# Filling the query stack for the split-precision score matmuls on the Activation engine (stack_q)

A Trainium2 kernel in raw Bass, reviewed for correctness before it was run.

## The reference

~~~python
import numpy as np
import jax
import jax.numpy as jnp
def _softmax(x, axis=-1):
    return jax.nn.softmax(x, axis=axis)
def _gelu(x):
    return jax.nn.gelu(x, approximate=True)
def _silu(x):
    return jax.nn.silu(x)
def _sigmoid(x):
    return jax.nn.sigmoid(x)
def _layernorm(x, axis=-1, eps=1e-05):
    m = jnp.mean(x, axis=axis, keepdims=True)
    v = jnp.var(x, axis=axis, keepdims=True)
    return (x - m) / jnp.sqrt(v + eps)
def _scatter_add(tgt, idx, src, axis=0):
    return tgt.at[idx].add(src)
def _segment_sum(src, seg, n):
    return jax.ops.segment_sum(src, seg, n)
kernel_name = 'mk_xattn_seq_d2_seqx_r2_1d3305'
def setup_inputs(seed: int=0):
    np.random.seed(seed)
    _w = jnp.asarray
    def _rec_inputs():
        import jax
        import jax.numpy as jnp
        _rk = jax.random.key(seed)
        x = -0.0003929 + 0.9999 * jax.random.normal(jax.random.fold_in(_rk, 1), (16, 512, 512), jnp.float32)
        _lenS = 512 - jax.random.randint(jax.random.fold_in(_rk, 7), (16,), 0, max(1, 512 // 4) + 1, jnp.int32)
        _lenS2 = 120 - jax.random.randint(jax.random.fold_in(_rk, 8), (16,), 0, max(1, 120 // 4) + 1, jnp.int32)
        _ctx_1024P = jax.random.normal(jax.random.fold_in(_rk, 11), (16, 16, 512), jnp.float32)
        _ctx_1024c = jax.random.dirichlet(jax.random.fold_in(_rk, 511), 0.3 * jnp.ones((16,), jnp.float32), (16, 120))
        _ctx_1024t = jnp.einsum('bsk,bkd->bsd', _ctx_1024c, _ctx_1024P)
        _ctx_1024t = _ctx_1024t * jax.lax.rsqrt(jnp.mean(jnp.square(_ctx_1024t)) + 1e-12) * 0.953939
        ctx_1024 = 2.81802e-05 + 1.00001 * (_ctx_1024t + 0.3 * jax.random.normal(jax.random.fold_in(_rk, 611), (16, 120, 512), jnp.float32))
        return (x, ctx_1024)
    x, ctx_1024 = _rec_inputs()
    def _L0_xattn_setup():
        import jax, jax.numpy as jnp
        import numpy as np
        B, L, D = (32, 256, 512)
        H, DK, DV = (8, 16, 16)
        def _xavier(key, shape):
            fan_in, fan_out = (shape[0], shape[1])
            std = (2.0 / (fan_in + fan_out)) ** 0.5
            return std * jax.random.normal(key, shape, dtype=jnp.float32)
        key = jax.random.key(seed)
        ks = jax.random.split(key, 11)
        return {'Q': jax.random.normal(ks[0], (B, L, D), jnp.float32), 'K': jax.random.normal(ks[1], (B, L, D), jnp.float32), 'V': jax.random.normal(ks[2], (B, L, D), jnp.float32), 'W_q': _xavier(ks[3], (D, H * DK)), 'W_k': _xavier(ks[4], (D, H * DK)), 'W_v': _xavier(ks[5], (D, H * DV)), 'W_o': _xavier(ks[6], (H * DV, D)), 'w1': _xavier(ks[7], (D, D)), 'b1': jnp.zeros((D,), jnp.float32), 'w2': _xavier(ks[8], (D, D)), 'b2': jnp.zeros((D,), jnp.float32)}
    _L0_xattn_all = _L0_xattn_setup()
    _L0_xattn_in = {k: v for k, v in _L0_xattn_all.items() if k in ('W_q', 'W_k', 'W_v', 'W_o', 'w1', 'b1', 'w2', 'b2')}
    del _L0_xattn_all
    def _L1_xattn_setup():
        import jax, jax.numpy as jnp
        import numpy as np
        B, SR, SF, D = (8, 1024, 1024, 512)
        key = jax.random.key(seed)
        k1, k2 = jax.random.split(key)
        H_real = jax.random.normal(k1, (B, SR, D), dtype=jnp.float32)
        H_fake = jax.random.normal(k2, (B, SF, D), dtype=jnp.float32)
        return {'H_real': H_real, 'H_fake': H_fake}
    _L1_xattn_all = _L1_xattn_setup()
    _L1_xattn_in = {k: v for k, v in _L1_xattn_all.items() if k in ()}
    del _L1_xattn_all
    return {'x': x, 'ctx_1024': ctx_1024, 'L0_xattn_W_q': _L0_xattn_in['W_q'], 'L0_xattn_W_k': _L0_xattn_in['W_k'], 'L0_xattn_W_v': _L0_xattn_in['W_v'], 'L0_xattn_W_o': _L0_xattn_in['W_o'], 'L0_xattn_w1': _L0_xattn_in['w1'], 'L0_xattn_b1': _L0_xattn_in['b1'], 'L0_xattn_w2': _L0_xattn_in['w2'], 'L0_xattn_b2': _L0_xattn_in['b2']}
def reference(x, ctx_1024, L0_xattn_W_q, L0_xattn_W_k, L0_xattn_W_v, L0_xattn_W_o, L0_xattn_w1, L0_xattn_b1, L0_xattn_w2, L0_xattn_b2):
    import jax
    import jax.numpy as jnp
    def _L0_xattn_ref(Q, K, V, W_q, W_k, W_v, W_o, w1, b1, w2, b2):
        import jax, jax.numpy as jnp
        import numpy as np
        B, L, D = (32, 256, 512)
        H, DK, DV = (8, 16, 16)
        def _xavier(key, shape):
            fan_in, fan_out = (shape[0], shape[1])
            std = (2.0 / (fan_in + fan_out)) ** 0.5
            return std * jax.random.normal(key, shape, dtype=jnp.float32)
        b, lq, _ = Q.shape
        lk = K.shape[1]
        Qh = (Q @ W_q).reshape(b, lq, H, DK)
        Kh = (K @ W_k).reshape(b, lk, H, DK)
        Vh = (V @ W_v).reshape(b, lk, H, DV)
        scale = 1.0 / jnp.sqrt(jnp.float32(DK))
        scores = jnp.einsum('bqhd,bkhd->bhqk', Qh, Kh) * scale
        attn = jax.nn.softmax(scores, axis=-1)
        ctx = jnp.einsum('bhqk,bkhd->bqhd', attn, Vh).reshape(b, lq, H * DV)
        attn_out = ctx @ W_o
        X = Q + attn_out
        h = jax.nn.relu(X @ w1.T + b1)
        ffn_out = h @ w2.T + b2
        return ffn_out + X
    def _L1_xattn_ref(H_real, H_fake):
        import jax, jax.numpy as jnp
        import numpy as np
        B, SR, SF, D = (8, 1024, 1024, 512)
        scores = jnp.einsum('brd,bfd->brf', H_real, H_fake)
        weights = jax.nn.softmax(scores, axis=-1)
        context = jnp.einsum('brf,bfd->brd', weights, H_fake)
        return H_real + context
    x = _L0_xattn_ref(x, ctx_1024, ctx_1024, L0_xattn_W_q, L0_xattn_W_k, L0_xattn_W_v, L0_xattn_W_o, L0_xattn_w1, L0_xattn_b1, L0_xattn_w2, L0_xattn_b2)
    x = _L1_xattn_ref(x, ctx_1024)
    return x
_drawn_inputs = setup_inputs
def setup_inputs(seed=0):
    import zlib
    import numpy as np
    out = dict(_drawn_inputs(seed))
    spreads = {'L0_xattn_b1': (0.0, 0.1), 'L0_xattn_b2': (0.0, 0.1)}
    factors = {}
    for name, (base, spread) in spreads.items():
        noise = np.random.default_rng([zlib.crc32(name.encode()), seed]).standard_normal(out[name].shape)
        drawn = base * np.exp(spread * noise) if base else spread * noise
        out[name] = jnp.asarray(drawn.astype(out[name].dtype))
    for name, factor in factors.items():
        out[name] = (out[name] * factor).astype(out[name].dtype)
    return out
~~~

## The kernel before

This version failed with a data race:

~~~text
PsumBankConflict: PSUM bank conflict (core 0): DVE READ(odds) and the earlier Activation READ(odds) both use PSUM bank 7, partitions 0-31, and nothing orders them: the earlier instruction is Activation instruction #9 and engine DVE is only synchronized with Activation instructions through #7. Two engines may not access one 2048-byte PSUM bank within the same 32-partition quadrant at the same time, reads included and whether or not their bytes overlap (here partitions 0-31 on Activation and 0-31 on DVE): the bank is one single-ported RAM per partition and the hardware does not arbitrate. On trn2 the NEFF runs to completion and NRT reports TRAINIUM_NC_ERROR_TYPE_PSUM_COLLISION (NRT_EXEC_COMPLETED_WITH_ERR, code 1004), a colliding read can return corrupted data and a colliding Activation or DVE write is mostly dropped; measured for every pairing of a PE write, an Activation read or write and a DVE read or write in one block, clean across quadrants and across banks. Order the two with a semaphore wait, or put them on different banks. (neuron-cc's scheduler fences such pairs, in a pass concourse does not run; Tile serializes the accesses to each PSUM bank.)
Prior Instruction I-456 : ACT TensorCopy out=[dt.float32r@q_stack_set+131072:[[2048, 32], [1, 512]]] in=[dt.float32@odds_set:[[512, 32], [1, 512]]] 
[cut]
~~~

~~~python
import concourse.bass as bass
from concourse import mybir
from concourse.alu_op_type import AluOpType
from contextlib import ExitStack
BATCHES, QUERIES, DIM, KEYS = 16, 512, 512, 120
HEADS, HEAD_DIM = 8, 16
PART = 128
CHUNKS = DIM // PART
TILES = QUERIES // PART
PROJ = HEADS * HEAD_DIM
HALF = HEADS // 2
SCALE = HEAD_DIM ** -0.5
PAIRS = HEADS // 2
PAIR_ROWS = 2 * HEAD_DIM
HALVES = [slice(0, QUERIES // 2), slice(QUERIES // 2, QUERIES)]
SWAP_HEADS = [(r + HEAD_DIM) % PAIR_ROWS for r in range(PAIR_ROWS)]
STACK = 3 * PAIR_ROWS
STACK_MAX = STACK + HEADS
HEAD_ORDER = [0, 2, 4, 6, 1, 3, 5, 7]
def cross_attention_ffn_attention(nc, xT_d, ctx_d, ctxT_d, wq_d, wk_d, wv_d, wo_d, w1T_d, b1_d, w2T_d, b2_d,
                                  ident_d, pair_rows_d, max_rows_d, outT_d):
    fp32, fp32r = mybir.dt.float32, mybir.dt.float32r
    ACT, AX = mybir.ActivationFunctionType, mybir.AxisListType
    ADD, SUB, MULT = AluOpType.add, AluOpType.subtract, AluOpType.mult
    with ExitStack() as ctx:
        def sb(name, shape, dt=fp32):
            return ctx.enter_context(nc.sbuf_tensor(name, shape, dt))
        def bank(name):
            return ctx.enter_context(nc.psum_tensor(name, [PART, 512], fp32))
        def sem(name):
            return ctx.enter_context(nc.semaphore(name))
        def split(name, shape):
            return sb(name + "_hi", shape, fp32r), sb(name + "_lo", shape, fp32r)
        wk = sb("wk", [PART, CHUNKS, PROJ])
        wv = sb("wv", [PART, CHUNKS, PROJ])
        wq = sb("wq", [PART, CHUNKS, PROJ])
        wo = sb("wo", [PROJ, DIM])
        wq_hi, wq_lo = split("wq", [PART, CHUNKS, PROJ])
        wo_hi, wo_lo = split("wo", [PROJ, DIM])
        w1T_hi, w1T_lo = split("w1T", [PART, CHUNKS, DIM])
        w2T_hi, w2T_lo = split("w2T", [PART, CHUNKS, DIM])
        b1 = sb("b1", [PART, CHUNKS])
        b2 = sb("b2", [PART, CHUNKS])
        ident = sb("ident", [PART, PART])
        pair_rows = sb("pair_rows", [PART, 2])
        max_rows = sb("max_rows", [PART, HEADS])
        xT = [sb(f"xT{p}", [PART, CHUNKS, QUERIES]) for p in range(2)]
        early_keysT = sb("early_keysT", [PART, CHUNKS, KEYS])
        late_keysT = sb("late_keysT", [PART, CHUNKS, KEYS])
        keys = [sb(f"keys{p}", [KEYS, DIM]) for p in range(2)]
        xT_hi, xT_lo = split("xT", [PART, CHUNKS, QUERIES])
        keys_hi, keys_lo = split("keys", [KEYS, DIM])
        k_parts = sb("k_parts", [STACK, PAIRS, KEYS], fp32r)
        k_stack = sb("k_stack", [PART, HEADS, KEYS], fp32r)
        v_ones = sb("v_ones", [KEYS, HEADS, PAIR_ROWS])
        q_stack = sb("q_stack", [PART, PAIRS, QUERIES], fp32r)
        neg_max = sb("neg_max", [PART, TILES, STACK_MAX])
        probs = sb("probs", [KEYS, HEADS, QUERIES])
        even_numer = sb("even_numer", [PROJ, QUERIES])
        even_sum = sb("even_sum", [PROJ, QUERIES])
        swapped_sum = sb("swapped_sum", [PROJ, QUERIES])
        inv_sum = sb("inv_sum", [PROJ, QUERIES])
        attnT = sb("attnT", [PROJ, QUERIES])
        attnT_hi, attnT_lo = split("attnT", [PROJ, QUERIES])
        x1T = sb("x1T", [PART, CHUNKS, QUERIES])
        x1T_hi, x1T_lo = split("x1T", [PART, CHUNKS, QUERIES])
        hT = sb("hT", [PART, 2, QUERIES])
        hT_hi, hT_lo = split("hT", [PART, CHUNKS, QUERIES])
        x2T = sb("x2T", [PART, CHUNKS, QUERIES])
        late_neg_max = sb("late_neg_max", [PART, TILES])
        late_probs = sb("late_probs", [PART, TILES, KEYS])
        late_sum = sb("late_sum", [PART, TILES])
        late_inv = sb("late_inv", [PART, TILES])
        late_norm = sb("late_norm", [PART, TILES, KEYS])
        late_probsT_hi, late_probsT_lo = split("late_probsT", [KEYS, QUERIES])
        outT = sb("outT", [PART, CHUNKS, QUERIES])
        w1T, w2T = x2T, outT
        late = [bank(f"late{i}") for i in range(2)]
        early = [bank(f"early{i}") for i in range(4)]
        evens = bank("evens")
        odds = bank("odds")
        out_banks = [late[0], late[1], early[2], early[3]]
        masks_loaded = sem("masks_loaded")
        kv_weights_loaded = sem("kv_weights_loaded")
        wq_loaded = sem("wq_loaded")
        small_loaded = sem("small_loaded")
        ffn_loaded = sem("ffn_loaded")
        first_x_loaded = [sem(f"first_x_loaded{c}") for c in range(CHUNKS)]
        x_loaded = [sem(f"x_loaded{p}") for p in range(2)]
        early_keysT_loaded = sem("early_keysT_loaded")
        late_keysT_loaded = sem("late_keysT_loaded")
        keys_loaded = [sem(f"keys_loaded{p}") for p in range(2)]
        out_stored = sem("out_stored")
        ones_set = sem("ones_set")
        pool_ready = sem("pool_ready")
        dve_ready = sem("dve_ready")
        wq_split = sem("wq_split")
        wo_split = sem("wo_split")
        w1_split = sem("w1_split")
        w2_split = sem("w2_split")
        first_x_rounded = sem("first_x_rounded")
        x_rounded = sem("x_rounded")
        x_split = sem("x_split")
        k_mm = sem("k_mm")
        v_mm = sem("v_mm")
        k_rounded = sem("k_rounded")
        k_split = sem("k_split")
        v_copied = sem("v_copied")
        k_built = sem("k_built")
        q_mm = sem("q_mm")
        q_rounded = sem("q_rounded")
        q_split = sem("q_split")
        q_stacked = sem("q_stacked")
        rank_mm = sem("rank_mm")
        max_done = sem("max_done")
        maxT_mm = sem("maxT_mm")
        max_stacked = sem("max_stacked")
        score_mm = sem("score_mm")
        exp_done = sem("exp_done")
        pv_mm = sem("pv_mm")
        even_sum_done = sem("even_sum_done")
        even_numer_done = sem("even_numer_done")
        sum_swapped = sem("sum_swapped")
        numer_done = sem("numer_done")
        inv_swapped = sem("inv_swapped")
        inv_done = sem("inv_done")
        attn_done = sem("attn_done")
        attn_rounded = sem("attn_rounded")
        attn_split = sem("attn_split")
        wo_mm = sem("wo_mm")
        x1_done = sem("x1_done")
        x1_rounded = sem("x1_rounded")
        x1_split = sem("x1_split")
        up_mm = sem("up_mm")
        h_rounded = sem("h_rounded")
        h_split = sem("h_split")
        down_mm = sem("down_mm")
        x2_done = sem("x2_done")
        late_score_mm = sem("late_score_mm")
        late_max_done = sem("late_max_done")
        late_exp_done = sem("late_exp_done")
        late_inv_done = sem("late_inv_done")
        late_norm_done = sem("late_norm_done")
        late_T_mm = sem("late_T_mm")
        late_T_rounded = sem("late_T_rounded")
        late_T_split = sem("late_T_split")
        keys_rounded = sem("keys_rounded")
        keys_split = sem("keys_split")
        out_mm = sem("out_mm")
        out_done = sem("out_done")
        block = ctx.enter_context(nc.Block())
        def run_steps(engine, step):
            step(-1, 1, has_late=False)
            step(0, 0, first=True)
            with engine.Fori(0, BATCHES // 2 - 2) as pair:
                step(pair, 1)
                step(pair + 1, 0)
            step(BATCHES // 2 - 2, 1)
            step(BATCHES // 2 - 1, 0, has_next=False)
            step(BATCHES // 2 - 1, 1, has_early=False)
        @block.sync
        def _(sp):
            def load_x(b, p):
                sp.dma_start(xT[p][:, :, :], xT_d[bass.ds(b, 1)].rearrange("o p c q -> p (o c) q")).then_inc(x_loaded[p], 16)
            def load_early_keysT(b):
                sp.dma_start(early_keysT[:, :, :], ctxT_d[bass.ds(b, 1)].rearrange("o p c k -> p (o c) k")).then_inc(early_keysT_loaded, 16)
            def load_late_keysT(b):
                sp.dma_start(late_keysT[:, :, :], ctxT_d[bass.ds(b, 1)].rearrange("o p c k -> p (o c) k")).then_inc(late_keysT_loaded, 16)
            def load_keys(b, p):
                sp.dma_start(keys[p][:, :], ctx_d[bass.ds(b, 1)].rearrange("o k d -> k (o d)")).then_inc(keys_loaded[p], 16)
            sp.dma_start(wk[:, :, :], wk_d).then_inc(kv_weights_loaded, 16)
            load_early_keysT(0)
            sp.dma_start(wv[:, :, :], wv_d).then_inc(kv_weights_loaded, 16)
            sp.dma_start(wq[:, :, :], wq_d).then_inc(wq_loaded, 16)
            for c in range(CHUNKS):
                sp.dma_start(xT[0][:, c, :], xT_d[0, :, c, :]).then_inc(first_x_loaded[c], 16)
            sp.dma_start(pair_rows[:, :], pair_rows_d).then_inc(masks_loaded, 16)
            sp.dma_start(max_rows[:, :], max_rows_d).then_inc(masks_loaded, 16)
            sp.dma_start(ident[:, :], ident_d).then_inc(small_loaded, 16)
            sp.dma_start(wo[:, :], wo_d).then_inc(small_loaded, 16)
            sp.dma_start(b1[:, :], b1_d).then_inc(small_loaded, 16)
            sp.dma_start(b2[:, :], b2_d).then_inc(small_loaded, 16)
            load_x(1, 1)
            sp.dma_start(w1T[:, :, :], w1T_d).then_inc(ffn_loaded, 16)
            sp.wait_ge(v_mm, 1)
            load_early_keysT(1)
            load_late_keysT(0)
            sp.dma_start(w2T[:, :, :], w2T_d).then_inc(ffn_loaded, 16)
            load_keys(0, 0)
            load_keys(1, 1)
            def step(pair, p, loads=True, last=False):
                b = 2 * pair + p
                if loads:
                    sp.wait_ge(v_mm, b + 2)
                    load_early_keysT(b + 2)
                    sp.wait_ge(x1_done, CHUNKS * b + CHUNKS)
                    load_x(b + 2, p)
                if not last:
                    sp.wait_ge(late_score_mm, b + 1)
                    load_late_keysT(b + 1)
                for c in range(CHUNKS):
                    sp.wait_ge(out_done, CHUNKS * b + c + 1)
                    sp.dma_start(outT_d[bass.ds(b, 1), :, c, :].rearrange("o p q -> p (o q)"), outT[:, c, :]).then_inc(out_stored, 16)
                if loads:
                    load_keys(b + 2, p)
            step(0, 0)
            with sp.Fori(0, BATCHES // 2 - 2) as pair:
                step(pair, 1)
                step(pair + 1, 0)
            step(BATCHES // 2 - 2, 1)
            step(BATCHES // 2 - 1, 0, loads=False)
            step(BATCHES // 2 - 1, 1, loads=False, last=True)
            sp.wait_ge(out_stored, 16 * CHUNKS * BATCHES)
        @block.gpsimd
        def _(pool):
            nc.gpsimd.memset(v_ones[:, :, :], 1.0).then_inc(ones_set, 1)
            pool.wait_ge(masks_loaded, 32)
            nc.gpsimd.tensor_copy(k_stack[:, :, :], max_rows[:, :].unsqueeze(2).to_broadcast([PART, HEADS, KEYS])).then_inc(pool_ready, 1)
            pool.wait_ge(pool_ready, 1)
            def build_k(n):
                pool.wait_ge(k_split, n + 1)
                stack = k_stack[0:STACK, :, :].rearrange("r (pair odd) k -> r pair odd k", odd=2)
                for odd in range(2):
                    rows = pair_rows[0:STACK, odd:odd + 1].unsqueeze(2).to_broadcast([STACK, PAIRS, KEYS])
                    nc.gpsimd.tensor_tensor(stack[:, :, odd, :], k_parts[:, :, :].bitcast(fp32), rows, MULT).then_inc(k_built, 1)
                    pool.wait_ge(k_built, 2 * n + odd + 1)
            build_k(0)
            def split_x(n, p):
                pool.wait_ge(x_rounded, n)
                nc.gpsimd.tensor_tensor(xT_lo[:, :, :], xT[p][:, :, :], xT_hi[:, :, :].bitcast(fp32), SUB).then_inc(x_split, 1)
                pool.wait_ge(x_split, n + 1)
            def step(pair, p, has_late=True, has_early=True, first=False, has_next=True):
                b = 2 * pair + p
                a = b + 1
                if has_early and has_next:
                    split_x(a + 1, p)
                if not has_late:
                    pool.wait_ge(ffn_loaded, 32)
                    nc.gpsimd.tensor_copy(w2T_hi[:, :, :], w2T[:, :, :]).then_inc(w2_split, 1)
                    pool.wait_ge(w2_split, 1)
                    nc.gpsimd.tensor_tensor(w2T_lo[:, :, :], w2T[:, :, :], w2T_hi[:, :, :].bitcast(fp32), SUB).then_inc(w2_split, 1)
                    pool.wait_ge(w2_split, 2)
                if has_late:
                    pool.wait_ge(keys_rounded, b + 1)
                    nc.gpsimd.tensor_tensor(keys_lo[:, :], keys[p][:, :], keys_hi[:, :].bitcast(fp32), SUB).then_inc(keys_split, 1)
                    pool.wait_ge(keys_split, b + 1)
                if has_early:
                    for c in range(CHUNKS):
                        pool.wait_ge(x1_rounded, CHUNKS * a + c + 1)
                        nc.gpsimd.tensor_tensor(x1T_lo[:, c, :], x1T[:, c, :], x1T_hi[:, c, :].bitcast(fp32), SUB).then_inc(x1_split, 1)
                    pool.wait_ge(x1_split, CHUNKS * (a + 1))
                if has_early and has_next:
                    build_k(a + 1)
            run_steps(pool, step)
        @block.scalar
        def _(act):
            act.wait_ge(ones_set, 1)
            act.wait_ge(masks_loaded, 32)
            def round_k(n):
                act.wait_ge(k_mm, n + 1)
                for pair_ in range(PAIRS):
                    last = nc.scalar.copy(k_parts[0:PAIR_ROWS, pair_, :], evens[PAIR_ROWS * pair_:PAIR_ROWS * (pair_ + 1), 0:KEYS])
                last.then_inc(k_rounded, 1)
            def copy_v(n, first_batch=False):
                act.wait_ge(v_mm, n + 1)
                if not first_batch:
                    act.wait_ge(pv_mm, 2 * n)
                halves = early[0][0:KEYS, 0:PROJ].rearrange("k (pair odd d) -> k pair odd d", odd=2, d=HEAD_DIM)
                pairs = v_ones[:, :, :].rearrange("k (pair odd) c -> k pair odd c", odd=2)
                nc.scalar.copy(pairs[:, :, 0, 0:HEAD_DIM], halves[:, :, 0, :])
                nc.scalar.copy(pairs[:, :, 1, HEAD_DIM:2 * HEAD_DIM], halves[:, :, 1, :]).then_inc(v_copied, 1)
            def stack_q(n):
                act.wait_ge(q_mm, n + 1)
                for half in range(2):
                    for pair_ in range(2 * half, 2 * half + 2):
                        nc.scalar.copy(q_stack[0:PAIR_ROWS, pair_, :], odds[PAIR_ROWS * pair_:PAIR_ROWS * (pair_ + 1), :]).then_inc(q_rounded, 1)
                    for pair_ in range(2 * half, 2 * half + 2):
                        last = nc.scalar.copy(q_stack[2 * PAIR_ROWS:STACK, pair_, :], odds[PAIR_ROWS * pair_:PAIR_ROWS * (pair_ + 1), :])
                    last.then_inc(q_stacked, 1)
            round_k(0)
            copy_v(0, first_batch=True)
            stack_q(0)
            def step(pair, p, has_late=True, has_early=True, first=False, has_next=True):
                b = 2 * pair + p
                a = b + 1
                def relu(c):
                    act.wait_ge(up_mm, CHUNKS * b + c + 1)
                    if first and c == 0:
                        act.wait_ge(small_loaded, 16 * 4)
                    if c >= 2 or not first:
                        act.wait_ge(h_split, CHUNKS * b + c - 1)
                    nc.scalar.activation(hT[:, c % 2, :], late[c % 2][:, :], ACT.Relu, bias=b1[:, c:c + 1])
                    nc.scalar.activation(hT_hi[:, c, :], late[c % 2][:, :], ACT.Relu, bias=b1[:, c:c + 1]).then_inc(h_rounded, 1)
                def stack_maxima():
                    act.wait_ge(maxT_mm, a + 1)
                    for half in range(2):
                        nc.scalar.copy(q_stack[STACK:STACK_MAX, 2 * half:2 * half + 2, :],
                                       evens[STACK:STACK_MAX, :].unsqueeze(1).to_broadcast([HEADS, 2, QUERIES])).then_inc(max_stacked, 1)
                def exp(i):
                    act.wait_ge(score_mm, HEADS * a + i + 1)
                    nc.scalar.activation(probs[:, HEAD_ORDER[i], :], early[i % 4][0:KEYS, :], ACT.Exp, scale=SCALE).then_inc(exp_done, 1)
                def late_exps():
                    act.wait_ge(late_max_done, b + 1)
                    for t in range(TILES):
                        nc.scalar.activation(late_probs[:, t, :], late[0][:, t * KEYS:(t + 1) * KEYS], ACT.Exp,
                                             bias=late_neg_max[:, t:t + 1], accum_out=late_sum[:, t:t + 1]).then_inc(late_exp_done, 1)
                def round_late_probsT():
                    act.wait_ge(late_T_mm, b + 1)
                    nc.scalar.copy(late_probsT_hi[:, :], late[1][0:KEYS, :]).then_inc(late_T_rounded, 1)
                def part_evens():
                    act.wait_ge(pv_mm, 2 * a + 1)
                    nc.scalar.activation(even_sum[:, :], evens[:, :], ACT.Identity, scale=pair_rows[:, 1:2]).then_inc(even_sum_done, 1)
                    nc.scalar.activation(even_numer[:, :], evens[:, :], ACT.Identity, scale=pair_rows[:, 0:1]).then_inc(even_numer_done, 1)
                def round_attn(half):
                    act.wait_ge(attn_done, 2 * a + half + 1)
                    nc.scalar.copy(attnT_hi[:, HALVES[half]], attnT[:, HALVES[half]]).then_inc(attn_rounded, 1)
                def round_x1(c):
                    act.wait_ge(x1_done, CHUNKS * a + c + 1)
                    nc.scalar.copy(x1T_hi[:, c, :], x1T[:, c, :]).then_inc(x1_rounded, 1)
                if has_late:
                    for c in range(CHUNKS):
                        relu(c)
                if has_early:
                    stack_maxima()
                    for i in range(HEADS):
                        exp(i)
                    part_evens()
                    round_attn(0)
                    round_attn(1)
                if has_late:
                    late_exps()
                if has_early and has_next:
                    round_k(a + 1)
                if has_early:
                    round_x1(0)
                    round_x1(1)
                    round_x1(2)
                if has_late:
                    round_late_probsT()
                if has_early:
                    round_x1(3)
                if has_early and has_next:
                    copy_v(a + 1)
                    stack_q(a + 1)
            run_steps(act, step)
        @block.vector
        def _(dve):
            nc.vector.memset(neg_max[:, :, :], 0.0).then_inc(dve_ready, 1)
            dve.wait_ge(dve_ready, 1)
            dve.wait_ge(wq_loaded, 16)
            nc.vector.tensor_copy(wq_hi[:, :, :], wq[:, :, :]).then_inc(wq_split, 1)
            dve.wait_ge(wq_split, 1)
            nc.vector.tensor_tensor(wq_lo[:, :, :], wq[:, :, :], wq_hi[:, :, :].bitcast(fp32), SUB).then_inc(wq_split, 1)
            for c in range(CHUNKS):
                dve.wait_ge(first_x_loaded[c], 16)
                nc.vector.tensor_copy(xT_hi[:, c, :], xT[0][:, c, :]).then_inc(first_x_rounded, 1)
                dve.wait_ge(first_x_rounded, c + 1)
                last = nc.vector.tensor_tensor(xT_lo[:, c, :], xT[0][:, c, :], xT_hi[:, c, :].bitcast(fp32), SUB)
            last.then_inc(x_split, 1)
            def split_wo():
                dve.wait_ge(small_loaded, 16 * 4)
                nc.vector.tensor_copy(wo_hi[:, :], wo[:, :]).then_inc(wo_split, 1)
                dve.wait_ge(wo_split, 1)
                nc.vector.tensor_tensor(wo_lo[:, :], wo[:, :], wo_hi[:, :].bitcast(fp32), SUB).then_inc(wo_split, 1)
            def split_k(n):
                dve.wait_ge(k_rounded, n + 1)
                for pair_ in range(PAIRS):
                    nc.vector.tensor_tensor(k_parts[2 * PAIR_ROWS:STACK, pair_, :], evens[PAIR_ROWS * pair_:PAIR_ROWS * (pair_ + 1), 0:KEYS],
                                            k_parts[0:PAIR_ROWS, pair_, :].bitcast(fp32), SUB)
                nc.vector.tensor_copy(k_parts[PAIR_ROWS:2 * PAIR_ROWS, :, :].bitcast(fp32),
                                      k_parts[0:PAIR_ROWS, :, :].bitcast(fp32)).then_inc(k_split, 1)
            def split_q(n):
                for pair_ in range(PAIRS):
                    dve.wait_ge(q_rounded, PAIRS * n + pair_ + 1)
                    nc.vector.tensor_tensor(q_stack[PAIR_ROWS:2 * PAIR_ROWS, pair_, :], odds[PAIR_ROWS * pair_:PAIR_ROWS * (pair_ + 1), :],
                                            q_stack[0:PAIR_ROWS, pair_, :].bitcast(fp32), SUB).then_inc(q_split, 1)
            split_k(0)
            split_q(0)
            def step(pair, p, has_late=True, has_early=True, first=False, has_next=True):
                b = 2 * pair + p
                a = b + 1
                pa = 1 - p
                def round_x():
                    dve.wait_ge(x_loaded[p], 16 * (pair + 1 + p))
                    nc.vector.tensor_copy(xT_hi[:, :, :], xT[p][:, :, :]).then_inc(x_rounded, 1)
                def split_w1():
                    dve.wait_ge(ffn_loaded, 32)
                    nc.vector.tensor_copy(w1T_hi[:, :, :], w1T[:, :, :]).then_inc(w1_split, 1)
                    dve.wait_ge(w1_split, 1)
                    nc.vector.tensor_tensor(w1T_lo[:, :, :], w1T[:, :, :], w1T_hi[:, :, :].bitcast(fp32), SUB).then_inc(w1_split, 1)
                def round_keys():
                    dve.wait_ge(keys_loaded[p], 16 * (pair + 1))
                    nc.vector.tensor_copy(keys_hi[:, :], keys[p][:, :]).then_inc(keys_rounded, 1)
                def maxima(i):
                    t, half = i % TILES, i // TILES
                    dve.wait_ge(rank_mm, HEADS * a + i + 1)
                    scores = early[i % 4][:, 0:HALF * KEYS].rearrange("q (h k) -> q h k", k=KEYS)
                    at = STACK + HALF * half
                    nc.vector.reduce_max(neg_max[:, t, at:at + HALF], scores, AX.X, negate=True).then_inc(max_done, 1)
                def split_h(c):
                    dve.wait_ge(h_rounded, CHUNKS * b + c + 1)
                    nc.vector.tensor_tensor(hT_lo[:, c, :], hT[:, c % 2, :], hT_hi[:, c, :].bitcast(fp32), SUB).then_inc(h_split, 1)
                def x2(c):
                    dve.wait_ge(down_mm, CHUNKS * b + c + 1)
                    nc.vector.scalar_tensor_tensor(x2T[:, c, :], late[c % 2][:, :], b2[:, c:c + 1], x1T[:, c, :], ADD, ADD).then_inc(x2_done, 1)
                def late_maxima():
                    dve.wait_ge(late_score_mm, b + 1)
                    scores = late[0][:, 0:TILES * KEYS].rearrange("q (t k) -> q t k", k=KEYS)
                    nc.vector.reduce_max(late_neg_max[:, :], scores, AX.X, negate=True).then_inc(late_max_done, 1)
                def late_normalise():
                    dve.wait_ge(late_exp_done, TILES * (b + 1))
                    nc.vector.reciprocal(late_inv[:, :], late_sum[:, :]).then_inc(late_inv_done, 1)
                    dve.wait_ge(late_inv_done, b + 1)
                    nc.vector.tensor_tensor(late_norm[:, :, :], late_probs[:, :, :],
                                            late_inv[:, :].unsqueeze(2).to_broadcast([PART, TILES, KEYS]), MULT).then_inc(late_norm_done, 1)
                def split_late_probsT():
                    dve.wait_ge(late_T_rounded, b + 1)
                    nc.vector.tensor_tensor(late_probsT_lo[:, :], late[1][0:KEYS, :], late_probsT_hi[:, :].bitcast(fp32), SUB).then_inc(late_T_split, 1)
                def merge_heads():
                    dve.wait_ge(pv_mm, 2 * a + 2)
                    dve.wait_ge(even_sum_done, a + 1)
                    nc.vector.scalar_tensor_tensor(swapped_sum[:, :], odds[:, :], pair_rows[:, 0:1], even_sum[:, :], MULT, ADD).then_inc(sum_swapped, 1)
                    dve.wait_ge(even_numer_done, a + 1)
                    nc.vector.scalar_tensor_tensor(attnT[:, :], odds[:, :], pair_rows[:, 1:2], even_numer[:, :], MULT, ADD).then_inc(numer_done, 1)
                    dve.wait_ge(sum_swapped, a + 1)
                def invert(half):
                    if half == 0:
                        dve.wait_ge(sum_swapped, a + 1)
                    else:
                        dve.wait_ge(inv_swapped, 2 * a + 1)
                    nc.vector.reciprocal(swapped_sum[:, HALVES[half]], swapped_sum[:, HALVES[half]]).then_inc(inv_swapped, 1)
                def swap_inverses(half):
                    nc.vector.stream_shuffle(inv_sum[:, HALVES[half]], swapped_sum[:, HALVES[half]], SWAP_HEADS).then_inc(inv_done, 1)
                def divide(half):
                    if half == 0:
                        dve.wait_ge(numer_done, a + 1)
                        dve.wait_ge(inv_swapped, 2 * a + 2)
                    dve.wait_ge(inv_done, 2 * a + half + 1)
                    nc.vector.tensor_tensor(attnT[:, HALVES[half]], attnT[:, HALVES[half]], inv_sum[:, HALVES[half]], MULT).then_inc(attn_done, 1)
                def split_attn(half):
                    dve.wait_ge(attn_rounded, 2 * a + half + 1)
                    nc.vector.tensor_tensor(attnT_lo[:, HALVES[half]], attnT[:, HALVES[half]], attnT_hi[:, HALVES[half]].bitcast(fp32), SUB).then_inc(attn_split, 1)
                def out(c):
                    dve.wait_ge(out_mm, CHUNKS * b + c + 1)
                    if c == 0 and not first:
                        dve.wait_ge(out_stored, 16 * CHUNKS * b)
                    nc.vector.tensor_tensor(outT[:, c, :], out_banks[c][:, :], x2T[:, c, :], ADD).then_inc(out_done, 1)
                def x1(c):
                    dve.wait_ge(wo_mm, CHUNKS * a + c + 1)
                    nc.vector.tensor_tensor(x1T[:, c, :], early[c][:, :], xT[pa][:, c, :], ADD).then_inc(x1_done, 1)
                if has_early:
                    for i in range(4):
                        maxima(i)
                if has_late:
                    split_h(0)
                    split_h(1)
                if has_early:
                    for i in range(4, HEADS):
                        maxima(i)
                if has_late:
                    split_h(2)
                    split_h(3)
                    x2(0)
                if has_early and has_next:
                    round_x()
                if has_late:
                    round_keys()
                    x2(1)
                    x2(2)
                else:
                    split_wo()
                    split_w1()
                if has_early:
                    merge_heads()
                    invert(0)
                if has_late:
                    x2(3)
                if has_early:
                    invert(1)
                    swap_inverses(0)
                    divide(0)
                    swap_inverses(1)
                    divide(1)
                if has_late:
                    late_maxima()
                if has_early:
                    split_attn(0)
                    split_attn(1)
                    x1(0)
                    x1(1)
                if has_late:
                    late_normalise()
                if has_early:
                    x1(2)
                    x1(3)
                if has_late:
                    split_late_probsT()
                if has_early and has_next:
                    split_k(a + 1)
                if has_late:
                    for c in range(CHUNKS):
                        out(c)
                if has_early and has_next:
                    split_q(a + 1)
            run_steps(dve, step)
        @block.tensor
        def _(pe):
            def three_passes(out, pairs, first=True, last=True):
                for n, ((w_hi, w_lo), (m_hi, m_lo)) in enumerate(pairs):
                    nc.tensor.matmul(out, w_hi, m_hi, start=first and n == 0, stop=False)
                    nc.tensor.matmul(out, w_hi, m_lo, start=False, stop=False)
                    result = nc.tensor.matmul(out, w_lo, m_hi, start=False, stop=last and n == len(pairs) - 1)
                return result
            def project_q(n, chunks, first_batch=False):
                if 0 in chunks:
                    pe.wait_ge(x_split, n + 1)
                    if not first_batch:
                        pe.wait_ge(numer_done, n)
                result = three_passes(odds[:, :], [((wq_hi[:, c, :], wq_lo[:, c, :]), (xT_hi[:, c, :], xT_lo[:, c, :]))
                                                    for c in chunks], first=0 in chunks, last=CHUNKS - 1 in chunks)
                if CHUNKS - 1 in chunks:
                    result.then_inc(q_mm, 1)
            def project_k(n):
                pe.wait_ge(early_keysT_loaded, 16 * (n + 1))
                for c in range(CHUNKS):
                    last = nc.tensor.matmul(evens[:, 0:KEYS], wk[:, c, :], early_keysT[:, c, :], start=c == 0, stop=c == CHUNKS - 1)
                last.then_inc(k_mm, 1)
            def project_v():
                for c in range(CHUNKS):
                    last = nc.tensor.matmul(early[0][0:KEYS, 0:PROJ], early_keysT[:, c, :], wv[:, c, :],
                                            start=c == 0, stop=c == CHUNKS - 1)
                last.then_inc(v_mm, 1)
            pe.wait_ge(kv_weights_loaded, 32)
            project_k(0)
            project_v()
            pe.wait_ge(wq_split, 2)
            project_q(0, range(CHUNKS), first_batch=True)
            def step(pair, p, has_late=True, has_early=True, first=False, has_next=True):
                b = 2 * pair + p
                a = b + 1
                def rank(i):
                    t, half = i % TILES, i // TILES
                    if i == 0:
                        pe.wait_ge(k_built, 2 * a + 2)
                        pe.wait_ge(v_copied, a + 1)
                    if t == 0:
                        pe.wait_ge(q_stacked, 2 * a + half + 1)
                        pe.wait_ge(q_split, PAIRS * a + 2 * half + 2)
                    if i == 1 and has_late:
                        pe.wait_ge(x1_done, CHUNKS * a)
                    if i == 2 and has_late and not first:
                        pe.wait_ge(out_done, CHUNKS * b)
                    if i >= 4:
                        pe.wait_ge(max_done, HEADS * a + i - 3)
                    for n in range(2):
                        pair_ = 2 * half + n
                        last = nc.tensor.matmul(early[i % 4][:, 2 * KEYS * n:2 * KEYS * (n + 1)], q_stack[0:STACK, pair_, t * PART:(t + 1) * PART],
                                                k_stack[0:STACK, 2 * pair_:2 * pair_ + 2, :], start=True, stop=True)
                    last.then_inc(rank_mm, 1)
                def transpose_maxima():
                    if not has_late:
                        pe.wait_ge(small_loaded, 16 * 4)
                    pe.wait_ge(max_done, HEADS * (a + 1))
                    for t in range(TILES):
                        last = nc.tensor.transpose(evens[0:STACK_MAX, t * PART:(t + 1) * PART], neg_max[:, t, :], ident[:, :])
                    last.then_inc(maxT_mm, 1)
                def score(i):
                    h = HEAD_ORDER[i]
                    if i < 4:
                        pe.wait_ge(max_stacked, 2 * a + 1 + i // 2)
                    else:
                        pe.wait_ge(exp_done, HEADS * a + i - 3)
                    nc.tensor.matmul(early[i % 4][0:KEYS, :], k_stack[0:STACK_MAX, h, :], q_stack[0:STACK_MAX, h // 2, :],
                                     start=True, stop=True).then_inc(score_mm, 1)
                def weigh_values(odd):
                    for j in range(PAIRS):
                        pe.wait_ge(exp_done, HEADS * a + HALF * odd + j + 1)
                        h, tile = 2 * j + odd, slice(PAIR_ROWS * j, PAIR_ROWS * (j + 1))
                        last = nc.tensor.matmul((odds if odd else evens)[tile, :], v_ones[:, h, :], probs[:, h, :],
                                                start=True, stop=True, tile_position=(0, PAIR_ROWS * j))
                    last.then_inc(pv_mm, 1)
                def project_out(c):
                    if c == 0:
                        pe.wait_ge(attn_split, 2 * a + 2)
                        if not has_late:
                            pe.wait_ge(wo_split, 2)
                    cols = slice(c * PART, (c + 1) * PART)
                    three_passes(early[c][:, :], [((wo_hi[:, cols], wo_lo[:, cols]), (attnT_hi[:, :], attnT_lo[:, :]))]).then_inc(wo_mm, 1)
                def up(f):
                    if first and f == 0:
                        pe.wait_ge(w1_split, 2)
                    if f < 2 and not first:
                        pe.wait_ge(out_done, CHUNKS * (b - 1) + f + 1)
                    if f >= 2:
                        pe.wait_ge(h_rounded, CHUNKS * b + f - 1)
                    cols = slice(f * PART, (f + 1) * PART)
                    for c in range(CHUNKS):
                        if f == 0:
                            pe.wait_ge(x1_split, CHUNKS * b + c + 1)
                        result = three_passes(late[f % 2][:, :], [((w1T_hi[:, c, cols], w1T_lo[:, c, cols]), (x1T_hi[:, c, :], x1T_lo[:, c, :]))],
                                              first=c == 0, last=c == CHUNKS - 1)
                    result.then_inc(up_mm, 1)
                def down(d):
                    if first and d == 0:
                        pe.wait_ge(w2_split, 2)
                    if d == 1:
                        pe.wait_ge(h_rounded, CHUNKS * (b + 1))
                    if d >= 2:
                        pe.wait_ge(x2_done, CHUNKS * b + d - 1)
                    cols = slice(d * PART, (d + 1) * PART)
                    for c in range(CHUNKS):
                        if d == 0:
                            pe.wait_ge(h_split, CHUNKS * b + max(c, 2) + 1)
                        result = three_passes(late[d % 2][:, :], [((w2T_hi[:, c, cols], w2T_lo[:, c, cols]), (hT_hi[:, c, :], hT_lo[:, c, :]))],
                                              first=c == 0, last=c == CHUNKS - 1)
                    result.then_inc(down_mm, 1)
                def late_scores():
                    pe.wait_ge(late_keysT_loaded, 16 * (b + 1))
                    for c in range(CHUNKS):
                        pe.wait_ge(x2_done, CHUNKS * b + max(c, 2) + 1)
                        for t in range(TILES):
                            last = nc.tensor.matmul(late[0][:, t * KEYS:(t + 1) * KEYS], x2T[:, c, t * PART:(t + 1) * PART],
                                                    late_keysT[:, c, :], start=c == 0 and t == 0, stop=c == CHUNKS - 1,
                                                    skip_group_check=True)
                    last.then_inc(late_score_mm, 1)
                def late_transpose():
                    pe.wait_ge(late_norm_done, b + 1)
                    for t in range(TILES):
                        last = nc.tensor.transpose(late[1][0:KEYS, t * PART:(t + 1) * PART], late_norm[:, t, :], ident[:, :])
                    last.then_inc(late_T_mm, 1)
                def output(c):
                    if c == 0:
                        pe.wait_ge(late_T_split, b + 1)
                        pe.wait_ge(keys_split, b + 1)
                    if c >= 2 and has_early:
                        pe.wait_ge(x1_done, CHUNKS * a + c + 1)
                    cols = slice(c * PART, (c + 1) * PART)
                    three_passes(out_banks[c][:, :], [((keys_hi[:, cols], keys_lo[:, cols]), (late_probsT_hi[:, :], late_probsT_lo[:, :]))]).then_inc(out_mm, 1)
                if has_late:
                    up(0)
                    up(1)
                if has_early:
                    for i in range(4):
                        rank(i)
                if has_late:
                    up(2)
                if has_early:
                    for i in range(4, HEADS):
                        rank(i)
                if has_late:
                    up(3)
                if has_early:
                    transpose_maxima()
                if has_late:
                    down(0)
                if has_early:
                    for i in range(4):
                        score(i)
                if has_late:
                    down(1)
                if has_early:
                    for i in range(4, HEADS):
                        score(i)
                if has_late:
                    down(2)
                if has_early:
                    weigh_values(0)
                    weigh_values(1)
                if has_late:
                    down(3)
                    late_scores()
                if has_early and has_next:
                    project_q(a + 1, range(3))
                    pe.wait_ge(even_numer_done, a + 1)
                    project_k(a + 1)
                if has_early:
                    for c in range(CHUNKS):
                        project_out(c)
                if has_late:
                    late_transpose()
                if has_early and has_next:
                    pe.wait_ge(x1_done, CHUNKS * a + 1)
                    project_v()
                    project_q(a + 1, range(3, 4))
                if has_late:
                    for c in range(CHUNKS):
                        output(c)
            run_steps(pe, step)
def kernel(x, ctx_1024, L0_xattn_W_q, L0_xattn_W_k, L0_xattn_W_v, L0_xattn_W_o,
           L0_xattn_w1, L0_xattn_b1, L0_xattn_w2, L0_xattn_b2):
    import numpy as np
    import concourse.bacc as bacc
    from concourse.bass_utils import run_bass_kernel_spmd
    def by_partition(w):
        w = np.asarray(w)
        return w.reshape(CHUNKS, PART, w.shape[1]).transpose(1, 0, 2)
    x, ctx = np.asarray(x), np.asarray(ctx_1024)
    row, head = np.arange(PART)[:, None], np.arange(HEADS)[None, :]
    inputs = {
        "xT": x.reshape(BATCHES, QUERIES, CHUNKS, PART).transpose(0, 3, 2, 1),
        "ctx": ctx,
        "ctxT": ctx.reshape(BATCHES, KEYS, CHUNKS, PART).transpose(0, 3, 2, 1),
        "wq": by_partition(L0_xattn_W_q),
        "wk": by_partition(L0_xattn_W_k),
        "wv": by_partition(L0_xattn_W_v),
        "wo": np.asarray(L0_xattn_W_o),
        "w1T": by_partition(np.asarray(L0_xattn_w1).T),
        "b1": np.asarray(L0_xattn_b1).reshape(CHUNKS, PART).T,
        "w2T": by_partition(np.asarray(L0_xattn_w2).T),
        "b2": np.asarray(L0_xattn_b2).reshape(CHUNKS, PART).T,
        "ident": np.eye(PART, dtype=np.float32),
        "pair_rows": (row // HEAD_DIM % 2 == head[:, :2]).astype(np.float32),
        "max_rows": (row == STACK + head).astype(np.float32),
    }
    inputs = {name + "_dram": np.ascontiguousarray(a) for name, a in inputs.items()}
    nc = bacc.Bacc("TRN2", target_bir_lowering=False, num_devices=1)
    args = [nc.dram_tensor(name, a.shape, mybir.dt.from_np(a.dtype), kind="ExternalInput").ap()
            for name, a in inputs.items()]
    outT = nc.dram_tensor("outT_dram", (BATCHES, PART, CHUNKS, QUERIES), mybir.dt.float32, kind="ExternalOutput").ap()
    cross_attention_ffn_attention(nc, *args, outT)
    result = run_bass_kernel_spmd(nc, [inputs], core_ids=[0]).results[0]["outT_dram"]
    return np.ascontiguousarray(result.transpose(0, 3, 2, 1)).reshape(BATCHES, QUERIES, DIM)
~~~

## The change

`stack_q` and `split_q` fill three 32-row blocks of `q_stack`: rounded queries, their residual, and the rounded queries again, so that one 96-row contraction yields the three-pass product. Activation rounds each head pair out of the `odds` PSUM bank, and Vector forms the residual from the same bank as soon as that pair is rounded. The third block now comes from the rounded rows already in SBUF, one copy per half. Activation therefore reads each `odds` quadrant once per batch, before Vector reads it.

~~~diff
--- before.py
+++ after.py
@@ -273,11 +273,11 @@
                 act.wait_ge(q_mm, n + 1)
                 for half in range(2):
                     for pair_ in range(2 * half, 2 * half + 2):
                         nc.scalar.copy(q_stack[0:PAIR_ROWS, pair_, :], odds[PAIR_ROWS * pair_:PAIR_ROWS * (pair_ + 1), :]).then_inc(q_rounded, 1)
-                    for pair_ in range(2 * half, 2 * half + 2):
-                        last = nc.scalar.copy(q_stack[2 * PAIR_ROWS:STACK, pair_, :], odds[PAIR_ROWS * pair_:PAIR_ROWS * (pair_ + 1), :])
-                    last.then_inc(q_stacked, 1)
+                    act.wait_ge(q_rounded, PAIRS * n + 2 * half + 2)
+                    nc.scalar.copy(q_stack[2 * PAIR_ROWS:STACK, 2 * half:2 * half + 2, :],
+                                   q_stack[0:PAIR_ROWS, 2 * half:2 * half + 2, :].bitcast(fp32)).then_inc(q_stacked, 1)
             round_k(0)
             copy_v(0, first_batch=True)
             stack_q(0)
             def step(pair, p, has_late=True, has_early=True, first=False, has_next=True):
~~~

## The check

The check is the build for the chip, then a run in the instruction-level simulator with its race detector on. The run must end, and the outputs must be finite and agree with the reference within bounds. The ways it can end:

A. it passes
B. a data race: two accesses to the same memory (SBUF, PSUM or DRAM) that nothing orders, a PSUM bank conflict among them
C. a semaphore race: a wait that different increments can meet, or an increment or clear that is not ordered with a wait and can change what the wait sees
D. deadlock or hang: instructions wait on each other for ever, whether the build finds the cycle, the simulator stops, or the run times out
E. NaN or inf turns up in an output or on the way
F. wrong values: finite, but they differ from the reference by more than the check allows
G. a read of memory that was never written or still holds another tile's data, or an access out of bounds
H. the build refuses the kernel: no space, an operand or instruction that the hardware rules do not allow, or a check of the builder such as low-precision accumulation
I. the chip stops the program with an error

## The review, before the run

**PSUM bank `odds`.**
- The old failure was Activation #9 re-reading quadrant 0 while Vector's `split_q` read it. That second read is gone.
- What remains is one Activation read per quadrant, ending in `.then_inc(q_rounded, 1)`. Vector waits `q_rounded, PAIRS * n + pair_ + 1` before reading the same quadrant.
- Activation may be on pair 1 while Vector is on pair 0. Those are different 32-partition quadrants, which the PSUM page of the Trainium skill calls clean.
- PE next writes `odds` in `weigh_values(1)`, after `rank` waited for `q_stacked` 2a+2 and `q_split` 4a+4, so both readers are done.
- `project_q(a+1)` waits `numer_done`, so `merge_heads` has finished reading.

**The new SBUF read.**
- Activation reads back rows it has just written, so a fence is needed. Half 0 waits for 4n+2 and half 1 for 4n+4. Four increments per batch give exactly those values after pairs 0–1 and 2–3.
- Only Activation increments `q_rounded`, in order. The wait can always be met and cannot be met by a later batch.
- Vector reads rows 0–31 and writes rows 32–63; Activation reads rows 0–31 and writes 64–95. There is no overlap.

**`q_stacked` count.** It is still one increment per half, two per batch. `rank` waits `2 * a + half + 1`. Since the copy follows the `q_rounded` wait, it covers rows 0–31 too. Rows 32–63 are covered by `q_split`.

**Reuse of `q_stack`.** Batch n+1 is written after `q_mm` n+2. PE issues that after every `score` of batch n, so old reads are finished. This also orders the new copy's read before the next overwrite.

**Operand rules.**
- Output is [32, 2, 512] at partition 64, input the same shape at partition 0; both starts are legal.
- Output dtype is fp32r, as the matmul operand was before. The input is bitcast to fp32, as `split_q` already does.
- `split_k` already copies between partition blocks of one tensor.

**Values.** Rounding an already rounded value changes nothing. Rows still pair as q_hi·k_hi, q_lo·k_hi, q_hi·k_lo.

The earlier run stopped in batch 0, so the rest needs its own reading.

- `evens`: `split_k` waits `k_rounded`. `transpose_maxima` follows `rank`'s wait on `k_built`, which follows `k_split`. `project_k` waits `even_numer_done`. Safe.
- `early`: `rank` 4–7 wait `max_done`, and scores 4–7 wait `exp_done`. `project_v` waits x1(0), and `rank(0)` waits `v_copied`. Outputs 2 and 3 wait x1(2) and x1(3). Safe.
- Last step without early work: outputs 2 and 3 are ordered behind batch 14's `out` reads, because `late_T_split` 16 follows them on Vector. Safe.
- `late`: up waits `out_done` or `h_rounded`, and down waits `h_split`, `h_rounded` or `x2_done`. `late_exps` waits `late_max_done`, and the late split waits `late_T_rounded`. Safe.
- `x_split` is incremented by Vector once and then by Pool. Pool waits `x_rounded`, which Vector raises after its own `x_split` increment. Ordered.
- `x_loaded[p]`: 16·(pair+1+p) gives 16 for batch 1, 16 for batch 2 and 32 for batch 3. Matches the loads.
- Trips: batch −1/0, then 0, 1–12 in the loop, 13, 14, 15. SP covers 0–15 likewise.
- Aliases: `w1T` is read by Vector before it writes `x2T`. `w2T` is read by Pool before `down`, and hence before `out`.
- Deadlock: the new wait is on Activation's own earlier copies, so it adds no cycle. In each step Vector reaches `merge_heads` before PE needs `numer_done`, and `split_attn` before `project_out`.
- Numerics: the early scores use three-pass products, and their softmax shift is the same rounded maximum for all keys of a query in a head.

The place that deserves the least trust is the late part of the steady-state step, where Vector, Activation and PE share `late` and `early`. The failing run never got that far. Every pair checked there has a wait.

Chances: A 88%, B 5%, C 1%, D 1.5%, E 0.5%, F 2%, G 0.5%, H 1%, I 0.5%.

Forecast: A.

## The result

The version passed the check.

## Why

The change removes the access that the tool named. The report has Activation instruction #9 writing `q_stack_set+131072`. A row of `q_stack` holds 4 × 512 = 2048 elements, so that offset is partition 64 of pair 0, the start of the third block.

Counted in batch 0, `round_k(0)` issues four copies, `copy_v` two, and `stack_q` then issues pairs 0 and 1 as #7 and #8. The old third-block copy of pair 0 is #9. Vector was synchronized through #7, because `split_q` waits only for `q_rounded, PAIRS * n + pair_ + 1`. The old version therefore read quadrant 0 of `odds` from both engines with nothing between them.

Now Activation reads each quadrant of `odds` once per batch, and that read carries `.then_inc(q_rounded, 1)`. Vector's read of the same quadrant waits for that count. While Vector works on pair 0, Activation may read pair 1, but the reads start at partitions 0 and 32, so they fall in different quadrants. The race detector accepted this.

The new read of `q_stack[0:PAIR_ROWS, 2 * half:2 * half + 2, :]` follows writes by the same engine. The line `act.wait_ge(q_rounded, PAIRS * n + 2 * half + 2)` asks for 4n + 2 and 4n + 4, exactly the counts after pairs 0–1 and pairs 2–3.
- One lower, and the second pair of the half would be read with no fence behind its write (not run).
- One higher in half 0, and the wait for 4n + 3 would stand before the copy that supplies the third increment, in Activation's own queue. That would hang (not run).

`q_stacked` still rises once per half, which matches `pe.wait_ge(q_stacked, 2 * a + half + 1)` in `rank`. An increment only once per batch would have left `rank` waiting for ever on half 1 of the first batch (not run). Rows 32–63 have their own wait, `q_split`, because the third-block copy does not depend on Vector.

Reuse holds through `act.wait_ge(q_mm, n + 1)`. For the next batch, PE raises `q_mm` in `project_q(a + 1, range(3, 4))`, after every `score(i)` of the current batch. The old rows are no longer read when Activation overwrites them.

The values keep their pairing: q_hi with k_hi, q_lo with k_hi, q_hi with k_lo. The third block copies an already rounded number, so a second rounding should leave it alone. The passing comparison agrees with this, though it does not isolate that step.

The earlier run stopped in batch 0, so it said nothing of later trips. The pass covers them as a whole: the full output agreed and no race was reported. It does not show which of the other waits are necessary, since no run leaves one out. It also does not show whether the detector would have objected without the new `q_rounded` wait, nor how much numerical margin remains.

## On a chip

The pass does not measure chip timing or rounding: how fp32r copies and three-pass matmuls round there, and what the table error of `Exp` does to this output, rest on nothing shown. The overlapping reads of `odds` in different quadrants should be clean, since the Trainium skill's PSUM page reports such pairs ran clean on trn2; this kernel has no chip run.

## The review in hindsight

The review was right, and the deciding step was its account of `odds`: "What remains is one Activation read per quadrant, ending in `.then_inc(q_rounded, 1)`." It set that against Vector's wait for the same count and so closed the reported conflict. It then tested the new dependency that the repair introduced, with 4n+2 and 4n+4 against four increments per batch, and saw that the wait lies only on Activation's earlier copies and cannot form a cycle.

It also saw that the earlier run ended in batch 0, and went through the other banks and the trip bounds instead of taking them as proven.

The statement "so a fence is needed" for the Activation read-back was right but came without a source. The VectorE page of the Trainium skill supports it: same-engine reads after a write with no semaphore were measured stale on trn2, a ScalarE accumulator output used as the next operation's scale among them. No run shows this kernel without the fence. The wait is present, so the forecast did not depend on it.

## What to carry to other kernels

When a PSUM conflict is repaired by taking data from an SBUF copy instead, check two things: that each remaining pair of accesses by two engines to one bank and quadrant is ordered by a wait, reads against reads included, and that the new SBUF read waits for the write it depends on, even on the same engine. Count that wait in both directions, since one too low leaves a write unfenced and one too high can wait on an increment behind it in the same queue. A run that stopped early clears nothing after its stopping point, so read the later trips afresh.
